# A change to a kernel

A Trainium2 kernel in Tile for eight cores. Each change is traced through the code before it is run; then its result is given, and at the end why.

## The inputs

From the reference program:

~~~python
kernel_name = 'mk_hybrid_d1_jaxref_r4_00306e'
~~~

The reference program's inputs, by name, type and shape, before any split over the cores:

~~~text
L0_attn_a_x: bfloat16 [1, 4096, 256]
L0_attn_a_Wq: bfloat16 [256, 256]
L0_attn_a_Wk: bfloat16 [256, 256]
L0_attn_a_Wv: bfloat16 [256, 256]
L0_attn_a_Wo: bfloat16 [256, 256]
L0_attn_a_bo: bfloat16 [256]
L0_attn_a_denom_bias: bfloat16 [1, 16, 1, 1]
L0_attn_b_q_proj_weight: bfloat16 [256, 256]
L0_attn_b_k_proj_weight: bfloat16 [256, 256]
L0_attn_b_v_proj_weight: bfloat16 [256, 256]
L0_attn_b_o_proj_weight: bfloat16 [256, 256]
L0_ffn_phi_w: bfloat16 [2048, 256]
L0_ffn_phi_b: bfloat16 [2048]
L0_ffn_expert_w: bfloat16 [64, 256, 256]
L0_ffn_expert_b: bfloat16 [64, 256]
~~~

## The kernel

This version passes the check below. Parts that the changes do not touch are left out, as marked.

~~~python
from contextlib import ExitStack
import concourse.bass as bass
from concourse import mybir
BF = mybir.dt.bfloat16
F32 = mybir.dt.float32
ACTF = mybir.ActivationFunctionType
# ... lines 7 to 13 stand in the diff
        "L0_attn_a_denom_bias": (None, m, None, None),
        "L0_ffn_expert_w": (m, None, None),
        "L0_ffn_expert_b": (m, None),
    }
def kernel(tc, ins, outs):
    nc = tc.nc
    V, S, G, PE, SP = nc.vector, nc.scalar, nc.gpsimd, nc.tensor, nc.sync
    out = outs[0]
    PSUM = bass.MemoryType.PSUM
    st = ExitStack()
    const = st.enter_context(tc.tile_pool(name="const", bufs=1))
    work = st.enter_context(tc.tile_pool(name="work", bufs=2))
    psS = st.enter_context(tc.tile_pool(name="psS", bufs=2, space=PSUM))
    psO = st.enter_context(tc.tile_pool(name="psO", bufs=1, space=PSUM))
    def exchange(dst, src, repeat=None, rearrange=None):
        with tc.collective(replica_groups=G8, shared_outs=[dst], sems=1) as cc:
            (recv,) = cc.sems
            inc = cc.remote_dma_broadcast_einops(
                dst, src, remote_sem=recv, repeat=repeat, rearrange=rearrange
            )
            cc.wait_inc(recv, inc, acquire=[dst])
    pid = SP.partition_id()
    x_sb = [const.tile([128, 256], F32, name="x_sb%d" % t) for t in range(4)]
    x_ld = [const.tile([128, 256], BF, name="x_ld%d" % t) for t in range(4)]
    xv = ins["L0_attn_a_x"][0].rearrange("(t r p) d -> t r p d", r=8, p=128)
    for t in range(4):
        SP.dma_start(out=x_ld[t][:], in_=xv[t, bass.ds(pid, 1)].rearrange("o p d -> (o p) d"))
    wn = {}
    for key, nm, eng in (
        ("qA", "L0_attn_a_Wq", S), ("kA", "L0_attn_a_Wk", S), ("vA", "L0_attn_a_Wv", S),
# ... lines 44 to 46 left out
    ):
        t_ = const.tile([128, 2, 256], BF, name="wn_" + key)
        eng.dma_start(out=t_[:], in_=ins[nm][:, :].rearrange("(o p) i -> p o i", p=128))
        wn[key] = t_
    phn = const.tile([128, 16, 256], BF, name="phn", tag="XTX")
    SP.dma_start(out=phn[:], in_=ins["L0_ffn_phi_w"][:, :].rearrange("(o p) i -> p o i", p=128))
    phb = const.tile([128, 2048], BF, name="phb")
    G.memset(phb[:], 0.0)
    SP.dma_start(out=phb[0:1, :], in_=ins["L0_ffn_phi_b"][:].partition_broadcast(1))
    ew = const.tile([128, 8, 2, 256], BF, name="ew")
    SP.dma_start(out=ew[:], in_=ins["L0_ffn_expert_w"][:, :, :].rearrange("n (k p) h -> p n k h", p=128))
    eb = const.tile([128, 2, 256], BF, name="eb")
# ... lines 59 to 61 left out
    bo = const.tile([128, 256], BF, name="bo")
    SP.dma_start(out=bo[:], in_=ins["L0_attn_a_bo"][:].partition_broadcast(128))
    db_ld = const.tile([128, 2], BF, name="db_ld")
    SP.dma_start(out=db_ld[:], in_=ins["L0_attn_a_denom_bias"][0, :, 0, 0].partition_broadcast(128))
    edb = const.tile([128, 2], F32, name="edb")
    def diag_fill(ap, pattern, base):
        G.affine_select(out=ap, in_=ap, pattern=pattern, compare_op=ALU.not_equal, fill=1.0,
                        base=base, channel_multiplier=1)
    ident = const.tile([128, 128], BF, name="ident")
    V.memset(ident[:], 0.0)
    diag_fill(ident[:], [[-1, 128]], 0)
    ones = const.tile([128, 128], BF, name="ones")
# ... lines 74 to 81 stand in the diff
    VA = [const.tile([128, 8, 2, 32], BF, name="VA%d" % t) for t in range(4)]
    U32 = mybir.dt.uint32
    for t in range(4):
        if t < 2:
            V.memset(QA[t][:].bitcast(U32), 0)
# ... lines 87 to 93 stand in the diff
    diag_fill(fold[:], [[-1, 64]], 0)
    diag_fill(fold[:], [[-1, 64]], -64)
    QT = [const.tile([128, 8, 128], BF, name="QT%d" % t) for t in range(4)]
    KT = [const.tile([128, 8, 128], BF, name="KT%d" % t) for t in range(4)]
    S.activation(out=edb[:], in_=db_ld[:], func=ACTF.Exp)
    WT = {a: const.tile([128, 2, 8, 3, 32], BF, name="WT" + a) for a in "AB"}
    WoT = {a: const.tile([32, 8, 256], BF, name="WoT" + a) for a in "AB"}
    phT = const.tile([128, 2, 2048], BF, name="phT")
    misc = dict(tag="misc")
    def prep_qkv(a):
        for qi, q in enumerate("qkv"):
            w = wn[q + a]
            ps = psO.tile([128, 2, 256], BF, name="wps", **misc)
            for i in range(2):
# ... lines 108 to 113 stand in the diff
            ps = psO.tile([32, 4, 256], BF, name="wps2", **misc)
            for r in range(4):
                for o in range(2):
# ... lines 117 to 122 stand in the diff
                ps = psO.tile([128, 1024], BF, name="wps3", **misc)
# ... lines 124 to 163 stand in the diff
        for T in range(8):
            for h in range(2):
                rows = slice(32 * h, 32 * h + 16)
                nk = 8 * t + T + 1
                mxs = work.tile([128, 9], F32, name="mxs")
                n = 0
                for k0 in range(0, nk, 4):
                    w = min(4, nk - k0)
                    ps = psS.tile([128, 512], F32, name="rmp", tag="sps")
                    PE.matmul(ps[:, 0:w * 128], lhsT=QT[t][rows, T],
                              rhs=KT[k0 // 8][rows, k0 % 8:k0 % 8 + w].rearrange("p t c -> p (t c)"),
                              start=True, stop=True)
                    if k0 + w == nk:
                        d = slice((w - 1) * 128, w * 128)
                        V.tensor_tensor(out=ps[:, d], in0=ps[:, d], in1=neg[:], op=ALU.add)
                    V.tensor_reduce(out=mxs[:, n:n + 1], in_=ps[:, 0:w * 128], axis=AX.X, op=ALU.max)
                    n += 1
                m = work.tile([128, 1], F32, name="mrow")
                hi = work.tile([128, 2], BF, name="mhi")
                V.tensor_reduce(out=m[:], in_=mxs[:, 0:n], axis=AX.X, op=ALU.max)
                V.tensor_scalar(out=hi[:, 0:1], in0=m[:], scalar1=-1.0, scalar2=None, op0=ALU.mult)
                V.scalar_tensor_tensor(out=hi[:, 1:2], in0=m[:], scalar=-1.0, in1=hi[:, 0:1],
                                       op0=ALU.mult, op1=ALU.subtract)
                for u in range(2):
                    V.tensor_copy(out=QAv[:, T, u, h, 16:18], in_=hi[:])
    def build(a, t):
        QAv = QA[t][:].rearrange("p T (u h c) -> p T u h c", u=2, h=2)
        KAv = KA[t][:].rearrange("p T (u h c) -> p T u h c", u=2, h=2)
        Rq = RX[t][:, :, 0:32].rearrange("p T (h c) -> p T h c", c=16)
# ... lines 193 to 214 stand in the diff
    TOT = CHK[:, 128:192].rearrange("p (j k) -> p j k", j=8)
# ... lines 216 to 330 stand in the diff
            if j % 2 == 0:
# ... lines 332 to 358 stand in the diff
    xns = {}
    ys = []
    xTs = {}
    def logits(ps, xT, q):
# ... lines 363 to 411 stand in the diff
        S.activation(out=E[t][:, q * 512:(q + 1) * 512], in_=lt[:], func=ACTF.Exp)
        mq = work.tile([128, 32], F32, name="mq")
        V.tensor_reduce(out=mq[:], in_=ps[:].rearrange("p (n k) -> p k n", k=32), axis=AX.X, op=ALU.max)
        if q == 0:
            mcs[t] = work.tile([128, 32], F32, name="mc")
            V.tensor_copy(out=mcs[t][:], in_=mq[:])
        else:
            V.tensor_tensor(out=mcs[t][:], in0=mcs[t][:], in1=mq[:], op=ALU.max)
    def shifted_exp_c(t, dst):
# ... lines 421 to 476 stand in the diff
        for u in range(2):
            V.bn_stats(out=stats[:, u], in_=xt[:, u])
            V.bn_aggr(out=mv[:, u], in_=stats[:, u])
        V.tensor_scalar(out=rstd[:], in0=mv[:, :, 1], scalar1=1e-5, scalar2=None, op0=ALU.add)
        G.tensor_tensor(out=rstd[:], in0=rstd[:], in1=mhalf[:, 0:2], op=ALU.pow)
        for u in range(2):
            V.tensor_scalar(out=xt[:, u], in0=xt[:, u], scalar1=mv[:, u, 0:1], scalar2=rstd[:, u:u + 1],
                            op0=ALU.subtract, op1=ALU.mult)
        thb = work.tile([128, 2, 256], BF, name="thb", bufs=1)
        S.activation(out=thb[:], in_=xt[:], func=ACTF.Tanh)
        tp = psO.tile([128, 2, 256], BF, name="thp", **misc)
        for i in range(2):
            for u in range(2):
                PE.transpose(tp[:, i, u * 128:(u + 1) * 128], thb[:, u, i * 128:(i + 1) * 128], ident[:])
        thT = work.tile([128, 2, 256], BF, name="thT", bufs=1)
        V.tensor_copy(out=thT[:], in_=tp[:])
        yp = psS.tile([128, 2, 256], F32, name="yp", tag="sps")
        for n in range(8):
            for i in range(2):
                PE.matmul(yp[32 * (n % 4):32 * (n % 4) + 32, n // 4], lhsT=thT[:, i, n * 32:(n + 1) * 32],
                          rhs=ew[:, n, i], start=(i == 0), stop=(i == 1), skip_group_check=True)
        yb = work.tile([128, 514], BF, name="yb", bufs=1)
        if a == "B":
# ... lines 500 to 502 left out
        V.tensor_tensor(out=yb[:, 0:512], in0=yp[:].rearrange("p u d -> p (u d)"), in1=eb[:].rearrange("p u d -> p (u d)"), op=ALU.add)
        YR = const.tile([128, 8, 514], BF, name="YR", tag="XR")
        exchange(YR[:], yb[:], repeat="R p f -> S p R f")
        ys.append(YR)
    def in_range(yb):
        ok = work.tile([128, 960], BF, name="ok", tag="s1", bufs=1)
        V.tensor_scalar(out=ok[:], in0=CHK[:], scalar1=1e35, scalar2=None, op0=ALU.is_le)
        V.scalar_tensor_tensor(out=ok[:], in0=CHK[:], scalar=1e-30, in1=ok[:], op0=ALU.is_ge, op1=ALU.mult)
        okm = work.tile([128, 1], BF, name="okm")
        V.tensor_reduce(out=okm[:], in_=ok[:], axis=AX.X, op=ALU.min)
        V.tensor_scalar(out=yb[:, 512:514], in0=okm[:].broadcast_to([128, 2]), scalar1=0.5, scalar2=None,
                        op0=ALU.is_lt)
    def out_of_range():
        ps = psO.tile([128, 8], F32, name="flp", **misc)
        PE.matmul(ps[:], lhsT=ones[:], rhs=ys[-1][:, :, 512], start=True, stop=True)
        fl = work.tile([128, 1], F32, name="fl")
        V.tensor_reduce(out=fl[:], in_=ps[:], axis=AX.X, op=ALU.add)
# ... lines 520 to 564 stand in the diff
    bad = out_of_range()
    slow = True
    E = [const.tile([128, 2048], BF, name="E%d" % t) for t in range(4)]
    D[0:3] = E[0:3]
    with tc.If(bad > 0):
        network()
    st.close()
~~~

## The check

Each version is built for the chip and then run in the instruction-level simulator with its race detector on. The run must end, and the outputs must be finite and agree with the reference within bounds. A version can fail by a data race, a semaphore race, a deadlock, NaN or inf, wrong values, a read of memory that it has not written, or a refusal by the build. The simulator fills memory that was never written with NaN and refuses most reads of bytes that still belong to an earlier tile. Tile gives a tile its slot at its first write; tiles of one tag take their slots in the order in which the code first writes them, while other ready work may be reordered; a deadlock over slots is found when the kernel is built.

## Change 1, to the kernel above

~~~diff
--- before.py
+++ after.py
@@ -7,7 +7,6 @@
 ALU = mybir.AluOpType
 AX = mybir.AxisListType
 G8 = [list(range(8))]
-DIAG = [(0, 0, 512, 0), (1, 512, 384, 128), (3, 896, 128, 384), (2, 1024, 256, 256)]
 def input_shard_spec():
     m = ("core_a", "core_b", "hbm")
     return {
@@ -74,8 +73,9 @@
     V.memset(ones[:], 1.0)
     mhalf = const.tile([128, 4], F32, name="mhalf")
     V.memset(mhalf[:], -0.5)
-    tri = const.tile([128, 128], BF, name="tri")
-    G.affine_select(out=tri[:], in_=ones[:], pattern=[[1, 128]], compare_op=ALU.is_ge, fill=0.0,
+    tri = const.tile([128, 4, 128], BF, name="tri")
+    V.memset(tri[:], 0.0)
+    G.affine_select(out=tri[:], in_=tri[:], pattern=[[0, 4], [1, 128]], compare_op=ALU.is_ge, fill=-1e30,
                     base=0, channel_multiplier=-1)
     QA = [const.tile([128, 8, 128], BF, name="QA%d" % t) for t in range(2)] * 2
     KA = [const.tile([128, 8, 128], BF, name="KA%d" % t) for t in range(2)] * 2
@@ -87,7 +87,7 @@
             V.memset(KA[t][:].bitcast(U32), 0)
             for u in range(4):
                 V.memset(KA[t][:, :, 32 * u + 16:32 * u + 18], 1.0)
-        G.memset(VA[t][:], 0.0)
+        V.memset(VA[t][:].bitcast(U32), 0)
         G.memset(VA[t][:, :, :, 16:17], 1.0)
     fold = const.tile([128, 64], BF, name="fold")
     G.memset(fold[:], 0.0)
@@ -108,6 +108,7 @@
                 for o in range(2):
                     PE.transpose(ps[:, i, o * 128:(o + 1) * 128], w[:, o, i * 128:(i + 1) * 128], ident[:])
             V.tensor_copy(out=WT[a][:, :, :, qi, :], in_=ps[:].rearrange("p i (s c) -> p i s c", c=32))
+            yield 1
     def prep_o(a):
         w = wn["o" + a]
         for rr in range(2):
@@ -117,6 +118,7 @@
                     PE.transpose(ps[:, r, o * 128:(o + 1) * 128],
                                  w[:, o, (rr * 4 + r) * 32:(rr * 4 + r) * 32 + 32], ident[:])
             V.tensor_copy(out=WoT[a][:, rr * 4:rr * 4 + 4, :], in_=ps[:])
+            yield 1
     def prep_phi():
         for i in range(2):
             for h in range(2):
@@ -124,40 +126,57 @@
                 for o in range(8):
                     PE.transpose(ps[:, o * 128:(o + 1) * 128], phn[:, h * 8 + o, i * 128:(i + 1) * 128], ident[:])
                 V.tensor_copy(out=phT[:, i, h * 1024:(h + 1) * 1024], in_=ps[:])
-    def ln_tile(t, xin):
+                yield 1
+    def ln_stats(xin):
         stats = work.tile([128, 6], F32, name="stats")
         mv = work.tile([128, 2], F32, name="mv")
         rstd = work.tile([128, 1], F32, name="rstd")
-        xn = work.tile([128, 256], BF, name="xn%d" % t, bufs=1)
         V.bn_stats(out=stats[:], in_=xin)
         V.bn_aggr(out=mv[:], in_=stats[:])
         V.tensor_scalar(out=rstd[:], in0=mv[:, 1:2], scalar1=1e-5, scalar2=None, op0=ALU.add)
         G.tensor_tensor(out=rstd[:], in0=rstd[:], in1=mhalf[:, 0:1], op=ALU.pow)
+        return mv, rstd
+    def ln_norm(t, xin, st_):
+        mv, rstd = st_
+        xn = work.tile([128, 256], BF, name="xn%d" % t, bufs=1)
         V.tensor_scalar(out=xn[:], in0=xin, scalar1=mv[:, 0:1], scalar2=rstd[:],
                         op0=ALU.subtract, op1=ALU.mult)
-        ps = psO.tile([128, 2, 128], BF, name="xtp", **misc)
+        return xn
+    def ln_turn(t, xn, ps):
         for i in range(2):
             PE.transpose(ps[:, i], xn[:, i * 128:(i + 1) * 128], ident[:])
         xT = work.tile([128, 2, 128], BF, name="xT%d" % t, bufs=1)
         V.tensor_copy(out=xT[:], in_=ps[:])
-        return xn, xT
-    RX = [const.tile([128, 8, 96], BF, name="RX%d" % t) for t in range(4)]
-    def qkv_tile(a, t, xT):
-        TX = work.tile([128, 8, 96], BF, name="TX")
+        return xT
+    RX0 = const.tile([128, 8, 96], BF, name="RX0")
+    RX1 = const.tile([128, 8, 3, 96], BF, name="RX1")
+    RX = [RX0[:]] + [RX1[:, :, i] for i in range(3)]
+    def front(a, t, TXt):
+        ps = psS.tile([128, 1536], F32, name="sps")
+        xin = x_ld[t][:]
+        if a == "B":
+            combine_mm(t, ps[:, 0:256])
+            V.tensor_tensor(out=x_sb[t][:], in0=x_sb[t][:], in1=ps[:, 0:256], op=ALU.add)
+            xin = x_sb[t][:]
+        xn = ln_norm(t, xin, ln_stats(xin))
+        xT = ln_turn(t, xn, ps[:, 256:384].bitcast(BF).rearrange("p (i c) -> p i c", i=2))
         for hf in range(2):
-            ps = psO.tile([128, 384], F32, name="qkvps", **misc)
+            o = ps[:, 512 * (1 + hf):512 * (1 + hf) + 384]
             for i in range(2):
-                PE.matmul(ps[:], lhsT=xT[:, i], rhs=WT[a][:, i, 4 * hf:4 * hf + 4].rearrange("p s q c -> p (s q c)"),
+                PE.matmul(o, lhsT=xT[:, i], rhs=WT[a][:, i, 4 * hf:4 * hf + 4].rearrange("p s q c -> p (s q c)"),
                           start=(i == 0), stop=(i == 1))
-            V.tensor_copy(out=TX[:, 4 * hf:4 * hf + 4, :], in_=ps[:].rearrange("p (s c) -> p s c", c=96))
-        exchange(RX[t][:], TX[:], rearrange="R p S f -> S p R f")
+            dst = TXt[:, 4 * hf:4 * hf + 4, :]
+            if hf:
+                S.copy(out=dst, in_=o.rearrange("p (s c) -> p s c", c=96))
+            else:
+                V.tensor_copy(out=dst, in_=o.rearrange("p (s c) -> p s c", c=96))
     def turn(src, dst, t):
         ps = psO.tile([128, 8, 128], BF, name="btp", **misc)
         for u in range(8):
             PE.transpose(ps[:, u], src[t][:, u], ident[:])
         V.tensor_copy(out=dst[t][:], in_=ps[:])
     def row_max(t, QAv):
-        neg = work.tile([128, 128], F32, name="neg", tag="lt", bufs=1)
+        neg = work.tile([128, 128], F32, name="neg", tag="xt", bufs=1)
         V.memset(neg[:], 0.0)
         G.affine_select(out=neg[:], in_=neg[:], pattern=[[-1, 128]], compare_op=ALU.is_ge, fill=-1e30,
                         base=0, channel_multiplier=1)
@@ -193,22 +212,29 @@
         Rk = RX[t][:, :, 32:64].rearrange("p T (h c) -> p T h c", c=16)
         Rv = RX[t][:, :, 64:96].rearrange("p T (h c) -> p T h c", c=16)
         for u in range(2):
-            V.tensor_copy(out=KAv[:, :, u, :, 0:16], in_=Rk)
-            V.tensor_copy(out=QAv[:, :, u, :, 0:16], in_=Rq)
+            (V if t == 0 else G).tensor_copy(out=KAv[:, :, u, :, 0:16], in_=Rk)
+        for u in range(2):
+            if t == 0:
+                S.copy(out=QAv[:, :, u, :, 0:16], in_=Rq)
+            else:
+                G.tensor_copy(out=QAv[:, :, u, :, 0:16], in_=Rq)
+        G.tensor_copy(out=VA[t][:, :, :, 0:16], in_=Rv)
         if a == "B" and not slow:
-            own = work.tile([128, 8, 2, 16], F32, name="own", bufs=1)
+            own = work.tile([128, 8, 2, 16], F32, name="own", tag="thb", bufs=1)
             V.tensor_tensor(out=own[:], in0=Rq, in1=Rk, op=ALU.mult)
             owns = work.tile([128, 8, 2], F32, name="owns", bufs=1)
             V.tensor_reduce(out=owns[:], in_=own[:], axis=AX.X, op=ALU.add)
             for u in range(2):
                 V.tensor_scalar(out=QAv[:, :, u, :, 16], in0=owns[:], scalar1=-1.0, scalar2=-240.0,
                                 op0=ALU.mult, op1=ALU.add)
+        yield 2
         turn(KA, KT, t)
+        yield 1
         turn(QA, QT, t)
-        V.tensor_copy(out=VA[t][:, :, :, 0:16], in_=Rv)
         if slow:
             row_max(t, QAv)
             turn(QA, QT, t)
+        yield 1
     OS = {}
     CHK = const.tile([128, 960], F32, name="CHK")
     DEN = CHK[:, 0:128].rearrange("p (a j k) -> p a j k", a=2, j=8)
@@ -216,115 +242,183 @@
     SD = CHK[:, 192:704].rearrange("p (a t n) -> p a t n", a=2, t=4)
     SC = CHK[:, 704:960].rearrange("p (a t n) -> p a t n", a=2, t=4)
     slow = False
-    def attention(a, hooks_before, hooks_after):
+    queue = []
+    named = {}
+    clock = [0]
+    def push(gen, name=None, front=False):
+        ent = [gen, clock[0]]
+        if front:
+            queue.insert(0, ent)
+        else:
+            queue.append(ent)
+        if name is not None:
+            named[name] = ent
+    def drain(name):
+        ent = named.pop(name, None)
+        if ent is not None and ent in queue:
+            for _ in ent[0]:
+                pass
+            if ent in queue:
+                queue.remove(ent)
+    def tick(n):
+        clock[0] += 1
+        for _ in range(n):
+            for ent in list(queue):
+                if ent[1] <= clock[0]:
+                    try:
+                        ent[1] = clock[0] + (next(ent[0]) or 1)
+                    except StopIteration:
+                        if ent in queue:
+                            queue.remove(ent)
+                    break
+    def attention(a):
         ai = "AB".index(a)
         flat = []
         for j in range(8):
+            flat.append(("D1", j, 0, None))
+            flat.append(("D2", j, 1, None))
             units = [(u % 2, u // 2) for u in range(8 * j)]
             for gi, b in enumerate(range(0, len(units), 3)):
-                flat.append(("off", j, gi, units[b:b + 3]))
-            for h in range(2):
-                flat.append(("diag", j, h, None))
-        acc = {}
-        def q_ap(g, j, lo):
-            r0 = 4 * (j % 2) + lo // 128
-            return QT[j // 2][32 * g:32 * g + 18, r0:4 * (j % 2) + 4].rearrange("p t c -> p (t c)")
+                grp = sorted(units[b:b + 3], key=lambda u: (u[1], u[0]))
+                if gi % 2 and len(grp) > 1:
+                    grp = grp[1:2] + grp[0:1] + grp[2:]
+                flat.append(("off", j, gi, grp))
+            if len(units) > 0:
+                flat[-1] = ("last",) + flat[-1][1:]
+        def q_ap(g, j, lo, hi=4):
+            r0 = 4 * (j % 2)
+            return QT[j // 2][32 * g:32 * g + 18, r0 + lo:r0 + hi].rearrange("p t c -> p (t c)")
         def k_ap(g, kt):
             return KT[kt // 8][32 * g:32 * g + 18, kt % 8]
+        def pieces(kind):
+            if kind == "D1":
+                return ([(h, d, 512 * h + 128 * d, 128, d, d + 1) for d in range(4) for h in range(2)]
+                        + [(h, 1, 1024 + 256 * h, 256, 2, 4) for h in range(2)])
+            return [(h, d, 512 * h + off, w, lo, 4) for d, off, w, lo in ((0, 0, 384, 1), (2, 384, 128, 3))
+                    for h in range(2)]
         def do_qk(gr):
             kind, j, gi, units = gr
             ps = psS.tile([128, 1536], F32, name="sps")
-            if kind == "off":
+            if kind in ("off", "last"):
                 for i, (h, kt) in enumerate(units):
                     g = (2 * kt + h) % 4
                     PE.matmul(ps[:, i * 512:(i + 1) * 512], lhsT=k_ap(g, kt), rhs=q_ap(g, j, 0), start=True, stop=True)
             else:
-                for d, off, w, lo in DIAG:
-                    g = gi + 2 * (d % 2)
-                    PE.matmul(ps[:, off:off + w], lhsT=k_ap(g, 4 * j + d), rhs=q_ap(g, j, lo), start=True, stop=True)
+                for h, d, off, w, lo, hi in pieces(kind):
+                    g = h + 2 * (d // 2 if lo == hi - 1 and kind == "D1" else d % 2)
+                    PE.matmul(ps[:, off:off + w], lhsT=k_ap(g, 4 * j + d), rhs=q_ap(g, j, lo, hi), start=True,
+                              stop=(kind == "D2" or w != 128), skip_group_check=True)
+                if kind == "D1":
+                    for h in range(2):
+                        PE.matmul(ps[:, 512 * h:512 * h + 512], lhsT=ident[:], rhs=tri[:].rearrange("p d c -> p (d c)"),
+                                  start=False, stop=True, skip_group_check=True)
             return ps
         def vmax(o, i0, i1):
             V.tensor_tensor(out=o, in0=i0, in1=i1, op=ALU.max)
         def do_exp(gr, ps):
             kind, j, gi, units = gr
-            n = 512 * len(units) if kind == "off" else 1280
-            pt = work.tile([128, 1536], BF, name="pt", bufs=3)
+            n = {"D1": 1536, "D2": 1024}.get(kind) or 512 * len(units)
+            pt = work.tile([128, 1536], BF, name="pt", bufs=5)
             S.activation(out=pt[:, 0:n], in_=ps[:, 0:n], func=ACTF.Exp, scale=0.25)
-            if kind == "diag":
-                for d, off, w, lo in DIAG:
-                    if a == "A":
-                        G.affine_select(out=pt[:, off:off + 128], in_=pt[:, off:off + 128], pattern=[[1, 128]],
-                                        compare_op=ALU.is_ge, fill=0.0, base=0, channel_multiplier=-1)
+            return pt
+        M, held, acc = {}, {}, {}
+        def do_max(gr, pt):
+            kind, j, gi, units = gr
+            if kind == "D1":
+                M[j] = work.tile([128, 2, 512], BF, name="M")
+                held["D1"] = pt
+                held["A"] = held["B"] = None
+                acc.clear()
+                return
+            m = M[j]
+            if kind == "D2":
+                d1 = held.pop("D1")
+                t1 = d1[:, 0:1024].rearrange("p (h q) -> p h q", h=2)
+                d2 = pt[:, 0:1024].rearrange("p (h q) -> p h q", h=2)
+                vmax(m[:, :, 128:512], t1[:, :, 128:512], d2[:, :, 0:384])
+                V.tensor_copy(out=m[:, :, 0:128], in_=t1[:, :, 0:128])
+                vmax(m[:, :, 256:512], m[:, :, 256:512], d1[:, 1024:1536].rearrange("p (h q) -> p h q", h=2))
+                vmax(m[:, :, 384:512], m[:, :, 384:512], d2[:, :, 384:512])
+                return
+            ty = "AB"[gi % 2]
+            hs = [h for h, _ in units]
+            n = 512 * len(hs)
+            if ty not in acc:
+                if held[ty] is None:
+                    held[ty] = (pt, hs)
+                else:
+                    p0, hs0 = held[ty]
+                    held[ty] = None
+                    t_ = work.tile([128, 1536], BF, name="acc" + ty, bufs=1)
+                    acc[ty] = (t_, hs0)
+                    if hs == hs0[:len(hs)]:
+                        vmax(t_[:, 0:n], p0[:, 0:n], pt[:, 0:n])
+                        if len(hs) < len(hs0):
+                            V.tensor_copy(out=t_[:, n:1536], in_=p0[:, n:1536])
                     else:
-                        V.tensor_tensor(out=pt[:, off:off + 128], in0=pt[:, off:off + 128], in1=tri[:], op=ALU.mult)
-            if a == "A":
-                if kind == "off":
-                    key = (j, "g%d" % (gi % 2))
-                    if key not in acc:
-                        acc[key] = (work.tile([128, 1536], BF, name="acc" + key[1]), n)
-                        V.tensor_copy(out=acc[key][0][:, 0:n], in_=pt[:, 0:n])
-                    else:
-                        vmax(acc[key][0][:, 0:n], acc[key][0][:, 0:n], pt[:, 0:n])
+                        V.tensor_copy(out=t_[:], in_=p0[:])
+                        o = 512 * hs0.index(hs[0])
+                        vmax(t_[:, o:o + 512], t_[:, o:o + 512], pt[:, 0:512])
+            else:
+                t_, hs0 = acc[ty]
+                if hs == hs0[:len(hs)]:
+                    vmax(t_[:, 0:n], t_[:, 0:n], pt[:, 0:n])
                 else:
-                    h = gi
-                    m = work.tile([128, 512], BF, name="mx%d" % h)
-                    acc[(j, h)] = m
-                    if j == 0:
-                        V.tensor_copy(out=m[:], in_=pt[:, 0:512])
-                        srcs = []
-                    else:
-                        srcs = []
-                        for gt in range(2):
-                            if (j, "g%d" % gt) in acc:
-                                tl, w_ = acc[(j, "g%d" % gt)]
-                                for i in range(w_ // 512):
-                                    if (gt + i) % 2 == h:
-                                        srcs.append(tl[:, i * 512:(i + 1) * 512])
-                        vmax(m[:], pt[:, 0:512], srcs.pop())
-                    for s_ in srcs:
-                        vmax(m[:], m[:], s_)
-                    for d, off, w, lo in DIAG[1:]:
-                        vmax(m[:, lo:512], m[:, lo:512], pt[:, off:off + w])
-            return pt
+                    assert len(hs) == 1
+                    o = 512 * hs0.index(hs[0])
+                    vmax(t_[:, o:o + 512], t_[:, o:o + 512], pt[:, 0:512])
+            if kind == "last":
+                mf = m[:].rearrange("p h q -> p (h q)")
+                for ty in "AB":
+                    src = acc.get(ty) or held[ty]
+                    if src is None:
+                        continue
+                    t_, hs = src
+                    assert hs[0:2] == [0, 1]
+                    vmax(mf, mf, t_[:, 0:1024])
+                    if len(hs) > 2:
+                        vmax(m[:, hs[2]], m[:, hs[2]], t_[:, 1024:1536])
         def do_pv(gr, pt, ops, started):
             kind, j, gi, units = gr
-            if kind == "off":
-                lst = [((2 * kt + h) % 4, h, kt, i * 512, 512, 0) for i, (h, kt) in enumerate(units)]
+            if kind in ("off", "last"):
+                lst = [((2 * kt + h) % 4, h, kt, i * 512, 512, 0, 4) for i, (h, kt) in enumerate(units)]
             else:
-                lst = [(gi + (2 * (d % 2) if j > 0 else 0), gi, 4 * j + d, off, w, lo) for d, off, w, lo in DIAG]
-            for g, h, kt, off, w, lo in lst:
-                PE.matmul(ops[32 * g:32 * g + 32, lo:512], lhsT=VA[kt // 8][:, kt % 8, h], rhs=pt[:, off:off + w],
-                          start=g not in started, stop=True, skip_group_check=True)
-                started.add(g)
-        def finish(j, ops):
+                lst = [(h, h, 4 * j + d, off, w, lo, hi) for h, d, off, w, lo, hi in pieces(kind)]
+            for g, h, kt, off, w, lo, hi in lst:
+                first = g not in started if w == 512 else kind == "D1" and w == 128
+                PE.matmul(ops[32 * g:32 * g + 32, 128 * lo:128 * hi], lhsT=VA[kt // 8][:, kt % 8, h],
+                          rhs=pt[:, off:off + w], start=first, stop=True, skip_group_check=True)
+                if w == 512 or kind == "D2":
+                    started.add(g)
+        def finish(j, osb):
             rows = 64 if j == 0 else 128
-            osb = work.tile([128, 512], BF, name="osb")
-            V.tensor_copy(out=osb[0:rows], in_=ops[0:rows])
             fps = psO.tile([128, 4, 2, 32], F32, name="fps", **misc)
             for t in range(4):
                 PE.matmul(fps[:, t], lhsT=osb[0:rows, t * 128:(t + 1) * 128], rhs=fold[0:rows], start=True, stop=True)
             on = work.tile([128, 4, 2, 32], F32, name="on")
             V.tensor_copy(out=on[:], in_=fps[:])
             den = DEN[:, ai, j].rearrange("p (t h) -> p t h", h=2)
+            G.tensor_copy(out=den, in_=on[:, :, :, 16])
             rden = work.tile([128, 4, 2], F32, name="rden")
-            V.tensor_copy(out=den, in_=on[:, :, :, 16])
             if a == "A":
+                yield 1
                 mps = psO.tile([128, 2, 4, 128], BF, name="mps", **misc)
                 for h in range(2):
                     for t in range(4):
-                        PE.transpose(mps[:, h, t], acc[(j, h)][:, t * 128:(t + 1) * 128], ident[:])
+                        PE.transpose(mps[:, h, t], M[j][:, h, t * 128:(t + 1) * 128], ident[:])
                 pm = work.tile([128, 2, 4], F32, name="pm")
                 V.tensor_reduce(out=pm[:], in_=mps[:], axis=AX.X, op=ALU.max)
+                tot = TOT[:, j].rearrange("p (t h) -> p t h", h=2)
                 for h in range(2):
-                    V.scalar_tensor_tensor(out=rden[:, :, h], in0=pm[:, h], scalar=edb[:, h:h + 1],
-                                           in1=den[:, :, h], op0=ALU.mult, op1=ALU.add)
-                V.tensor_copy(out=TOT[:, j].rearrange("p (t h) -> p t h", h=2), in_=rden[:])
-                V.reciprocal(out=rden[:], in_=rden[:])
+                    V.scalar_tensor_tensor(out=tot[:, :, h], in0=pm[:, h], scalar=edb[:, h:h + 1],
+                                           in1=on[:, :, h, 16], op0=ALU.mult, op1=ALU.add)
+                V.reciprocal(out=rden[:], in_=tot)
             else:
-                V.reciprocal(out=rden[:], in_=den)
+                V.reciprocal(out=rden[:], in_=on[:, :, :, 16])
             ob = work.tile([128, 4, 2, 16], BF, name="ob")
             V.tensor_tensor(out=ob[:], in0=on[:, :, :, 0:16],
                             in1=rden[:].unsqueeze(3).broadcast_to([128, 4, 2, 16]), op=ALU.mult)
+            yield 2
             tps = psO.tile([32, 4, 128], BF, name="tps", **misc)
             for t in range(4):
                 PE.transpose(tps[:, t], ob[:, t].rearrange("p h c -> p (h c)"), ident[:])
@@ -332,27 +426,45 @@
                 OS[j // 2] = work.tile([32, 8, 128], BF, name="OS")
             V.tensor_copy(out=OS[j // 2][:, 4 * (j % 2):4 * (j % 2) + 4], in_=tps[:])
         pss = {}
-        done_hooks = set()
         def qk(i):
-            j = flat[i][1]
-            if j not in done_hooks:
-                done_hooks.add(j)
-                hooks_before(j)
+            t = flat[i][1] // 2
+            drain(("build", t))
             pss[i] = do_qk(flat[i])
         qk(0)
         qk(1)
         ops, started = None, None
         for i, gr in enumerate(flat):
+            kind, j = gr[0:2]
             pt = do_exp(gr, pss.pop(i))
             if i + 2 < len(flat):
                 qk(i + 2)
             if ops is None:
                 ops, started = psO.tile([128, 512], F32, name="ops"), set()
             do_pv(gr, pt, ops, started)
-            if gr[0] == "diag" and gr[2] == 1:
-                finish(gr[1], ops)
+            end = kind == "last" or kind == "D2" and j == 0
+            if end:
+                rows = 64 if j == 0 else 128
+                osb = work.tile([128, 512], BF, name="osb")
+                V.tensor_copy(out=osb[0:rows], in_=ops[0:rows])
                 ops = None
-                hooks_after(gr[1])
+            if a == "A":
+                do_max(gr, pt)
+            if end:
+                if j >= 2:
+                    drain(("finish", j - 2))
+                drain(("finish", j - 1))
+                push(finish(j, osb), ("finish", j), front=True)
+                if j % 2:
+                    if j < 7:
+                        push(post(a, j // 2), ("post", j // 2))
+                        if j == 5:
+                            push(early(a), "early")
+            tick(2 if len(queue) > 1 else 1)
+        drain(("finish", 7))
+        while queue:
+            for _ in queue[0][0]:
+                pass
+            queue.pop(0)
     E = [const.tile([128, 2048], BF, name="E%d" % t) for t in range(4)]
     D = E[0:3] + [const.tile([128, 2048], BF, name="D3")]
     CT = const.tile([128, 16, 4, 128], BF, name="CT")
@@ -363,49 +475,121 @@
         for i in range(2):
             PE.matmul(ps[:], lhsT=xT[:, i], rhs=phT[:, i, q * 512:(q + 1) * 512], start=(i == 0), stop=False)
         PE.matmul(ps[:], lhsT=ones[:], rhs=phb[:, q * 512:(q + 1) * 512], start=False, stop=True)
+    def project(a, t, OT, ps):
+        for r in range(8):
+            PE.matmul(ps, lhsT=OT[:, r], rhs=WoT[a][:, r], start=(r == 0), stop=(r == 7))
+        V.tensor_tensor(out=x_sb[t][:], in0=x_sb[t][:], in1=ps, op=ALU.add)
+    def spread(t):
+        OT = work.tile([32, 8, 128], BF, name="OT")
+        exchange(OT[:], OS[t][:], rearrange="R p S f -> S p R f")
+        return OT
+    def expo(t, q, ps):
+        if slow:
+            shifted_exp(t, q, ps)
+        else:
+            S.activation(out=E[t][:, q * 512:(q + 1) * 512], in_=ps, func=ACTF.Exp)
     def post(a, t):
         ai = "AB".index(a)
-        late = t == 3
-        OT = work.tile([32, 8, 128], BF, name="OT")
-        exchange(OT[:], OS[t][:], rearrange="R p S f -> S p R f")
+        drain(("prep_o", a))
+        OT = spread(t)
+        yield 5
         ps = psO.tile([128, 256], F32, name="opps", **misc)
-        for r in range(8):
-            PE.matmul(ps[:], lhsT=OT[:, r], rhs=WoT[a][:, r], start=(r == 0), stop=(r == 7))
-        if a == "A":
-            V.tensor_tensor(out=x_sb[t][:], in0=x_ld[t][:], in1=ps[:], op=ALU.add)
-            V.tensor_tensor(out=x_sb[t][:], in0=x_sb[t][:], in1=bo[:], op=ALU.add)
-        else:
-            V.tensor_tensor(out=x_sb[t][:], in0=x_sb[t][:], in1=ps[:], op=ALU.add)
-        xn, xT = ln_tile(t, x_sb[t][:])
-        xns[t] = xn
-        xTs[t] = xT
+        project(a, t, OT, ps[:])
+        st_ = ln_stats(x_sb[t][:])
+        yield 2
+        xns[t] = xn = ln_norm(t, x_sb[t][:], st_)
+        yield 1
+        xTs[t] = ln_turn(t, xn, psO.tile([128, 2, 128], BF, name="xtp", **misc))
+        drain("prep_phi")
+        yield 1
         for q in range(4):
-            if late:
-                ps = psS.tile([128, 512], F32, name="lps", tag="sps")
-            else:
-                ps = psO.tile([128, 512], F32, name="lps2", **misc)
-            logits(ps, xT, q)
-            if slow:
-                shifted_exp(t, q, ps)
-            else:
-                S.activation(out=E[t][:, q * 512:(q + 1) * 512], in_=ps[:], func=ACTF.Exp)
+            ps = psO.tile([128, 512], F32, name="lps2", **misc)
+            logits(ps, xTs[t], q)
+            expo(t, q, ps[:])
+            yield 1
+        yield 1
+        Ev = E[t][:].rearrange("p (n k) -> p n k", k=32)
         with nc.allow_low_precision("softmax sums"):
-            Ev = E[t][:].rearrange("p (n k) -> p n k", k=32)
+            c2 = sums_c(t, G)
             s1 = work.tile([128, 64, 16], BF, name="s1", bufs=1)
-            V.tensor_tensor(out=s1[:], in0=Ev[:, :, 0:16], in1=Ev[:, :, 16:32], op=ALU.add)
+            G.tensor_tensor(out=s1[:], in0=Ev[:, :, 0:16], in1=Ev[:, :, 16:32], op=ALU.add)
             s2 = work.tile([128, 64, 8], BF, name="s2", bufs=1)
-            V.tensor_tensor(out=s2[:], in0=s1[:, :, 0:8], in1=s1[:, :, 8:16], op=ALU.add)
+            G.tensor_tensor(out=s2[:], in0=s1[:, :, 0:8], in1=s1[:, :, 8:16], op=ALU.add)
+            yield 4
+            scale_c(ai, t, c2, G)
+            yield 3
             V.tensor_reduce(out=SD[:, ai, t], in_=s2[:], axis=AX.X, op=ALU.add)
             rsd = work.tile([128, 64], F32, name="rsd")
             V.reciprocal(out=rsd[:], in_=SD[:, ai, t])
-            if not late:
-                post_c(a, t)
-            V.tensor_tensor(out=D[t][:].rearrange("p (n k) -> p n k", k=32), in0=Ev,
+            G.tensor_tensor(out=D[t][:].rearrange("p (n k) -> p n k", k=32), in0=Ev,
                             in1=rsd[:].unsqueeze(2).broadcast_to([128, 64, 32]), op=ALU.mult)
+        yield 2
+        for h in range(2):
+            turn_c(t, h)
+            yield 1
+    def post_last(a):
+        ai = "AB".index(a)
+        t = 3
+        OT = spread(t)
+        ps = psO.tile([128, 256], F32, name="opps", **misc)
+        project(a, t, OT, ps[:])
+        xns[t] = xn = ln_norm(t, x_sb[t][:], ln_stats(x_sb[t][:]))
+        xTs[t] = ln_turn(t, xn, psO.tile([128, 2, 128], BF, name="xtp", **misc))
+        lp = psS.tile([128, 1536], F32, name="sps")
+        XT_ = const.tile([128, 8, 512], BF, name="XT_", tag="XTX")
+        Ev = E[t][:].rearrange("p (n k) -> p n k", k=32)
+        Dv = D[t][:].rearrange("p (n k) -> p n k", k=32)
+        rsd = work.tile([128, 64], F32, name="rsd")
+        for q in range(4):
+            ps = lp[:, 512 * q:512 * q + 512] if q < 3 else psO.tile([128, 512], F32, name="lps2", **misc)[:]
+            logits(ps, xTs[t], q)
+            expo(t, q, ps)
+        xp = None
+        for q in range(4):
+            e = slice(16 * q, 16 * q + 16)
+            V.tensor_reduce(out=SD[:, ai, t, e], in_=Ev[:, e], axis=AX.X, op=ALU.add)
+            V.reciprocal(out=rsd[:, e], in_=SD[:, ai, t, e])
+            V.tensor_tensor(out=Dv[:, e], in0=Ev[:, e], in1=rsd[:, e].unsqueeze(2).broadcast_to([128, 16, 32]),
+                            op=ALU.mult)
+            for s_ in (2 * q, 2 * q + 1):
+                if s_ % 3 == 0:
+                    xp = psS.tile([128, 1536], F32, name="sps")
+                o = xp[:, 512 * (s_ % 3):512 * (s_ % 3) + 512]
+                for u in range(2):
+                    c = 2 * s_ + u
+                    PE.matmul(o[:, 256 * u:256 * u + 256], lhsT=D[t][:, c * 128:(c + 1) * 128], rhs=xn[:],
+                              start=True, stop=True, skip_group_check=True)
+                S.copy(out=XT_[:, s_], in_=o)
+        XR = const.tile([128, 8, 512], BF, name="XR", tag="XR")
+        exchange(XR[:], XT_[:], rearrange="R p S f -> S p R f")
+        return XR
+    xe = const.tile([128, 512], F32, name="xe")
+    def early(a):
+        for t in range(3):
+            drain(("post", t))
+        XT_ = const.tile([128, 8, 512], BF, name="XT_", tag="XTX")
+        XR = const.tile([128, 8, 512], BF, name="XR", tag="XR")
+        yield 2
+        for s_ in range(8):
+            ps = psO.tile([128, 2, 256], F32, name="xps", **misc)
+            for u in range(2):
+                c = 2 * s_ + u
+                for t in range(3):
+                    PE.matmul(ps[:, u], lhsT=D[t][:, c * 128:(c + 1) * 128], rhs=xns[t][:], start=(t == 0), stop=(t == 2))
+            V.tensor_copy(out=XT_[:, s_], in_=ps[:].rearrange("p u d -> p (u d)"))
+            yield 1
+        exchange(XR[:], XT_[:], rearrange="R p S f -> S p R f")
+        yield 5
+        ps = psO.tile([128, 512], F32, name="xes", **misc)
+        for r in range(8):
+            PE.matmul(ps[:], lhsT=ident[:], rhs=XR[:, r], start=(r == 0), stop=(r == 7))
+            if r == 3:
+                yield 1
+        V.tensor_copy(out=xe[:], in_=ps[:])
     mcs = {}
     def shifted_exp(t, q, ps):
         md = work.tile([128, 16], F32, name="md")
-        lt = work.tile([128, 512], F32, name="lt", bufs=1)
+        lt = work.tile([128, 512], F32, name="lt", tag="xt", bufs=1)
         V.tensor_reduce(out=md[:], in_=ps[:].rearrange("p (n k) -> p n k", k=32), axis=AX.X, op=ALU.max)
         V.tensor_tensor(out=lt[:].rearrange("p (n k) -> p n k", k=32), in0=ps[:].rearrange("p (n k) -> p n k", k=32),
                         in1=md[:].unsqueeze(2).broadcast_to([128, 16, 32]), op=ALU.subtract)
@@ -421,56 +605,49 @@
         for q in range(4):
             ps = psO.tile([128, 512], F32, name="lps2", **misc)
             logits(ps, xTs[t], q)
-            lt = work.tile([128, 512], F32, name="lt", bufs=1)
+            lt = work.tile([128, 512], F32, name="lt", tag="xt", bufs=1)
             V.tensor_tensor(out=lt[:].rearrange("p (n k) -> p n k", k=32),
                             in0=ps[:].rearrange("p (n k) -> p n k", k=32),
                             in1=mcs[t][:].unsqueeze(1).broadcast_to([128, 16, 32]), op=ALU.subtract)
             S.activation(out=dst[:, q * 512:(q + 1) * 512], in_=lt[:], func=ACTF.Exp)
-    def post_c(a, t):
-        ai = "AB".index(a)
+    cn = {}
+    def sums_c(t, eng):
+        Cn = cn[t] = work.tile([128, 2048], BF, name="Cn", bufs=1)
+        Ec = E[t]
+        if slow:
+            Ec = Cn
+            shifted_exp_c(t, Cn)
+        c1 = work.tile([128, 1024], BF, name="c1", tag="s1", bufs=1)
+        eng.tensor_tensor(out=c1[:], in0=Ec[:, 0:1024], in1=Ec[:, 1024:2048], op=ALU.add)
+        c2 = work.tile([128, 512], BF, name="c2", bufs=1)
+        eng.tensor_tensor(out=c2[:], in0=c1[:, 0:512], in1=c1[:, 512:1024], op=ALU.add)
+        return c2
+    def scale_c(ai, t, c2, eng):
+        V.tensor_reduce(out=SC[:, ai, t], in_=c2[:].rearrange("p (n k) -> p k n", k=32), axis=AX.X, op=ALU.add)
+        rsc = work.tile([128, 32], BF, name="rsc")
+        V.reciprocal(out=rsc[:], in_=SC[:, ai, t])
+        eng.tensor_tensor(
+            out=cn[t][:].rearrange("p (n k) -> p n k", k=32),
+            in0=(cn[t] if slow else E[t])[:].rearrange("p (n k) -> p n k", k=32),
+            in1=rsc[:].unsqueeze(1).broadcast_to([128, 64, 32]), op=ALU.mult)
+    def turn_c(t, h):
+        ps = psO.tile([128, 8, 128], BF, name="ctp", **misc)
+        for c in range(8):
+            PE.transpose(ps[:, c], cn[t][:, (8 * h + c) * 128:(8 * h + c + 1) * 128], ident[:])
+        V.tensor_copy(out=CT[:, 8 * h:8 * h + 8, t], in_=ps[:])
+    def post_c_last(a):
         with nc.allow_low_precision("softmax sums"):
-            Cn = work.tile([128, 2048], BF, name="Cn", bufs=1)
-            Ec = E[t]
-            if slow:
-                Ec = Cn
-                shifted_exp_c(t, Cn)
-            c1 = work.tile([128, 1024], BF, name="c1", bufs=1)
-            V.tensor_tensor(out=c1[:], in0=Ec[:, 0:1024], in1=Ec[:, 1024:2048], op=ALU.add)
-            c2 = work.tile([128, 512], BF, name="c2", bufs=1)
-            V.tensor_tensor(out=c2[:], in0=c1[:, 0:512], in1=c1[:, 512:1024], op=ALU.add)
-            V.tensor_reduce(out=SC[:, ai, t], in_=c2[:].rearrange("p (n k) -> p k n", k=32), axis=AX.X, op=ALU.add)
-            rsc = work.tile([128, 32], BF, name="rsc")
-            V.reciprocal(out=rsc[:], in_=SC[:, ai, t])
-            (V if t == 3 else G).tensor_tensor(
-                out=Cn[:].rearrange("p (n k) -> p n k", k=32),
-                in0=Ec[:].rearrange("p (n k) -> p n k", k=32),
-                in1=rsc[:].unsqueeze(1).broadcast_to([128, 64, 32]), op=ALU.mult)
+            scale_c("AB".index(a), 3, sums_c(3, V), V)
         for h in range(2):
-            ps = psO.tile([128, 8, 128], BF, name="ctp", **misc)
-            for c in range(8):
-                PE.transpose(ps[:, c], Cn[:, (8 * h + c) * 128:(8 * h + c + 1) * 128], ident[:])
-            V.tensor_copy(out=CT[:, 8 * h:8 * h + 8, t], in_=ps[:])
-    def experts():
-        XT_ = const.tile([128, 8, 512], BF, name="XT_", tag="XTX")
-        XR = const.tile([128, 8, 512], BF, name="XR", tag="XR")
-        for s in range(8):
-            ps = psS.tile([128, 2, 256], F32, name="xps", tag="sps")
-            for u in range(2):
-                c = 2 * s + u
-                for t in range(4):
-                    PE.matmul(ps[:, u], lhsT=D[t][:, c * 128:(c + 1) * 128], rhs=xns[t][:], start=(t == 0), stop=(t == 3))
-            if s % 2:
-                V.tensor_copy(out=XT_[:, s], in_=ps[:].rearrange("p u d -> p (u d)"))
-            else:
-                S.copy(out=XT_[:, s], in_=ps[:].rearrange("p u d -> p (u d)"))
-        exchange(XR[:], XT_[:], rearrange="R p S f -> S p R f")
-        return XR
+            turn_c(3, h)
     def experts2(a, XR):
         sp = psS.tile([128, 2, 256], F32, name="sp", tag="sps")
         for r in range(8):
             PE.matmul(sp[:].rearrange("p u d -> p (u d)"), lhsT=ident[:], rhs=XR[:, r], start=(r == 0), stop=(r == 7))
         xt = work.tile([128, 2, 256], F32, name="xt", bufs=1)
-        V.tensor_scalar(out=xt[:], in0=sp[:], scalar1=-33000.0, scalar2=65000.0, op0=ALU.max, op1=ALU.min)
+        V.tensor_tensor(out=xt[:].rearrange("p u d -> p (u d)"), in0=sp[:].rearrange("p u d -> p (u d)"), in1=xe[:],
+                        op=ALU.add)
+        V.tensor_scalar(out=xt[:], in0=xt[:], scalar1=-33000.0, scalar2=65000.0, op0=ALU.max, op1=ALU.min)
         stats = work.tile([128, 2, 6], F32, name="stats2")
         mv = work.tile([128, 2, 2], F32, name="mv2")
         rstd = work.tile([128, 2], F32, name="rstd2")
@@ -520,45 +697,46 @@
         fi = work.tile([128, 1], mybir.dt.int32, name="fi")
         V.tensor_copy(out=fi[:], in_=fl[:])
         return nc.values_load(fi[0:1, 0:1], min_val=0, max_val=1024)
-    def combine(t, dst):
+    def combine_mm(t, ps):
         Y = ys[-1][:, :, 0:512].rearrange("p r (u d) -> p r u d", u=2)
-        ps = psS.tile([128, 256], F32, name="cps", tag="sps")
         for c in range(16):
-            PE.matmul(ps[:], lhsT=CT[:, c, t], rhs=Y[:, c // 2, c % 2], start=(c == 0), stop=(c == 15))
-        V.tensor_tensor(out=dst, in0=x_sb[t][:], in1=ps[:], op=ALU.add)
-    def enter(a, t):
-        if a == "B":
-            combine(t, x_sb[t][:])
-        _, xT = ln_tile(t, x_ld[t][:] if a == "A" else x_sb[t][:])
-        qkv_tile(a, t, xT)
-        build(a, t)
+            PE.matmul(ps, lhsT=CT[:, c, t], rhs=Y[:, c // 2, c % 2], start=(c == 0), stop=(c == 15))
     def network():
         for a in "AB":
+            if a == "A":
+                if not slow:
+                    for _ in prep_qkv("A"):
+                        pass
+                for t in range(4):
+                    G.tensor_tensor(out=x_sb[t][:], in0=x_ld[t][:], in1=bo[:], op=ALU.add)
+            TX0 = work.tile([128, 8, 96], BF, name="TX0", bufs=1)
+            TX1 = work.tile([128, 8, 3, 96], BF, name="TX1", bufs=1)
+            front(a, 0, TX0[:])
+            exchange(RX0[:], TX0[:], rearrange="R p S f -> S p R f")
+            for t in range(1, 4):
+                front(a, t, TX1[:, :, t - 1])
+            for _ in build(a, 0):
+                pass
+            exchange(RX1[:].rearrange("p r t f -> p r (t f)"), TX1[:].rearrange("p r t f -> p r (t f)"),
+                     rearrange="R p S f -> S p R f")
+            for t in range(1, 4):
+                push(build(a, t), ("build", t))
             if a == "A" and not slow:
-                prep_qkv("A")
-            enter(a, 0)
-            def before(j, a=a):
-                if 1 <= j <= 3:
-                    enter(a, j)
-            def after(j, a=a):
-                if a == "A" and not slow:
-                    if j == 0:
-                        prep_o("A")
-                        prep_phi()
-                    if j == 3:
-                        prep_qkv("B")
-                        prep_o("B")
-                if j % 2:
-                    post(a, j // 2)
-            attention(a, before, after)
-            XR = experts()
-            post_c(a, 3)
+                push(prep_o("A"), ("prep_o", "A"))
+                push(prep_phi(), "prep_phi")
+                push(prep_qkv("B"))
+                push(prep_o("B"))
+            attention(a)
+            XR = post_last(a)
+            post_c_last(a)
             experts2(a, XR)
         ov = out[0].rearrange("(t r p) d -> t p r d", r=8, p=128)
         for t in range(4):
             FO = const.tile([128, 8, 256], BF, name="FO%d" % t, tag="E%d" % t)
             fo = work.tile([128, 256], BF, name="fo")
-            combine(t, fo[:])
+            ps = psS.tile([128, 256], F32, name="cps", tag="sps")
+            combine_mm(t, ps[:])
+            V.tensor_tensor(out=fo[:], in0=x_sb[t][:], in1=ps[:], op=ALU.add)
             exchange(FO[:], fo[:], repeat="R p f -> S p R f")
             (SP, S)[t % 2].dma_start(out=ov[t], in_=FO[:])
     network()
~~~

### Trace

1. Hunks in order.
 - `DIAG` goes; `tri` becomes [128, 4, 128] BF holding 0 or -1e30; `VA` is zeroed through U32 on Vector.
 - `prep_*` become generators. `ln_tile` splits into `ln_stats`, `ln_norm`, `ln_turn`. `front` replaces `qkv_tile`, using a three-bank `sps` tile. `RX` becomes `RX0` plus slices of `RX1`; `neg` moves to tag `xt`.
 - `build` yields; copies go to GpSimd and Scalar; `own` takes tag `thb`.
 - `attention` gets a work queue, D1/D2 diagonal groups for both heads, a mask added by matmul in PSUM, `pt` with bufs=5, `M`, `accA`/`accB`, and `finish` as a generator.
 - `post`, `post_last`, `early` (tags `XTX`, `XR`, `misc`), `xe`, and split C-softmax functions.
 - `combine_mm` and a rewritten `network`.

2. PSUM space. `sps` is 1536 fp32 = 6144 bytes = 3 banks, times 2 bufs = 6. In `psO`, `misc` is one bank and `ops` one. The sum is 8 of 8 banks, so it fits.

3. `front`. `combine_mm` uses columns 0:256 of bank 0, and the transposes use 256:384 seen as 256 bf16, which is [128, 2, 128]. Does a transpose clobber an open sum? For B, the `V.tensor_tensor` reading `ps[:, 0:256]` feeds `xn`, hence the transposes, so the sum is finished. The q/k/v outputs 512:896 and 1024:1408 each stay within one bank. `TX1` is fully written by t=1..3 before its exchange.

4. Mask operand. `tri[p, d, c]` keeps 0 where c - p >= 0 and takes -1e30 elsewhere. With `lhsT=ident`, the product is `tri` itself: keys on partitions, queries on columns. The sign and orientation are right, provided the product is added to the scores.

5. D1 in `do_qk`. `pieces("D1")` gives, for d = 0..3 and h = 0, 1, an output at 512*h + 128*d of width 128, all with `start=True`. For h = 0 these are columns 0:128, 128:256, 256:384, 384:512: four matmuls into one 2 KiB bank (512 fp32), each over all 128 partitions. Then comes `PE.matmul(ps[:, 512 * h:512 * h + 512], lhsT=ident[:], ... start=False`. Are the bits of all 512 columns set at that point?
 The Trainium skill's PSUM page says that a first-matmul flag clears the written-bits of the whole 2 KiB bank on the quadrants written, leaving the data, and that a matmul without the flag overwrites where the bit is clear.
 By hand for bank 0: d=0 sets 0:128. d=1 clears the bank and sets 128:256. d=2 clears it and sets 256:384. d=3 clears it and sets 384:512. TensorE matmuls complete in order, so this is the state met by the mask matmul.
 It therefore adds on 384:512 only and overwrites 0:384 with plain 0 or -1e30. Scores for d = 0, 1, 2 are lost. After exp with scale 0.25 those blocks hold 1 or 0, whatever Q and K are. Bank 1 (h = 1) goes the same way. `skip_group_check=True` only names a check to skip; it changes no flags.

6. D1 and D2 in `do_pv`. `first = g not in started if w == 512 else kind == "D1" and w == 128`. For h = 0 (g = 0, rows 0:32 of `ops`), the four 128-wide pieces each start, so after d=3 only 384:512 has its bits. The 256-wide piece (d=1, columns 256:512) has start False: it overwrites 256:384, dropping the d=2 diagonal product, and adds on 384:512.
 Now 256:512 are set. D2's 384-wide piece on columns 128:512 then overwrites 128:256, dropping the d=1 diagonal product there, and adds elsewhere. Columns 0:128 still have clear bits. For j=0 nothing follows them, so the d=0 product survives. For j>=1 the first later 512-wide matmul with g=0 has start False, since D2 put g in `started`, and overwrites 0:128. The same holds for g=1. This is a second, independent loss.

7. Do these losses stay finite? The column that gives the denominator is made by the same matmuls from exp values of at least 0. In j=0 the surviving blocks include masked ones, so the denominator there stays positive. Fully written banks also leave no unwritten read: columns 0:512 of `ps` are all written, and so is 1024:1536. For D2, 0:384 and 384:512 per head are written, so `ps[:, 0:1024]` is covered.

8. Max path. Groups of three have heads 0,1,0 for even gi, and after the swap 0,1,1 for odd gi. At j=1 the sizes are 3,3,2; the last, [0,1], matches the prefix and `t_[:, n:1536]` is copied from `p0`. At j=2, gi=5 has only h=1, offset 512. At j=7, gi=18 is [0,1]. Both asserts hold. Held `pt` tiles are read at most two groups later, under five slots.

9. Slots of `M` and `osb` (bufs=2). `drain(("finish", j - 1))` runs at the end of j, before group j+1 is processed, so the older `M` is released before its slot is wanted.

10. `early` holds `misc` tile `xes` over `yield 1` after r=3. Can `finish(6)` claim `misc` in between? If c is the clock at the end of j=5, `early` starts at c+1, its eight steps run c+3..c+10, the exchange is at c+11, the first half of `xes` at c+16 and the rest at c+17. Eighteen groups of j=6 put `finish(6)` after that. By this count no overlap arises there.

11. Tags `XTX` and `XR`. In `early`, `XT_` is reached after `drain(("post", t))`, and `post` drains `prep_phi`, so reads of `phn` precede it in the code. `YR` of A is last read by `front` for B, before B's `XR`. This ordering forms no cycle.

12. Operands. The new GpSimd work (`KAv`, `VA`, `den`, softmax sums) has SBUF operands only; PSUM reads remain on Vector and Scalar. That is legal for GpSimd.

13. Weighing. The builder, race and slot checks followed show nothing earlier. Steps 5 and 6 are certain on every schedule, because matmul order on TensorE fixes the bits. Scores of three diagonal blocks in four are replaced by the mask, and partial P·V sums are dropped, in both heads and both attention layers. The forecast is finite outputs that miss the reference. The doubt left is whether the simulator clears bits over the whole bank.

Verdict before the run: it gives wrong values (chance of passing: 24 in 100).

### Result

The version failed with a data race.

~~~text
concourse.bass_interp.WorkerRaceCondition: Worker process crashed during simulation: 1 (exit code 1), 2 (exit code 1), 4 (exit code 1), 5 (exit code 1), 7 (exit code 1), 8 (exit code 1)
Worker 1 raised bass_rust.PsumBankConflict: PSUM bank conflict (core 0): PE WRITE(sps_369) and the earlier PE WRITE(sps_369) both use PSUM bank 0, partitions 0-31, and nothing orders them: the earlier instruction is PE instruction #110 and engine PE is only synchronized with PE instructions through #104. PSUM collision: two Tensor Engine matmuls from different row tiles (stationary operands at SBUF partitions 0 and 64, tiling mode 32x128) write the same PSUM bank quadrant (partitions 0-127 and 0-127) without ordering. The PE array runs different row tiles of one tiling mode concurrently; on tr [cut]
Prior Instruction I-372 :  PE Matmult out=[dt.float32@sps_369_set+128:[[1536, 128], [1, 128]]] in=[dt.bfloat16@QT0_207_set+128:[[1024, 18], [1, 128]], dt.bfloat16@KT0_211_set+128:[[1024, 18], [1, 128]]] start_tensor_calc=True stop_tensor_calc=False tile_size=(32, 128) tile_position=(0, 0) ldweights=False  layer=timed_kernel
Current Instruction I-374 :  PE Matmult out=[dt.float32@sps_369_set+256:[[1536, 128], [1, 128]]] in=[dt.bfloat16@QT0_207_set+65792:[[1024, 18], [1, 128]], dt.bfloat16@KT0_211_set+65792:[[1024, 18], [1, 128]]] start_tensor_calc=True stop_tensor_calc=False tile_size=(32, 128) tile_position=(64, 0) ldweights=False  layer=timed_kernel
Prior Instruction Traceback:
File "kernel.py", line 742, in kernel
network()
File "kernel.py", line 729, in network
attention(a)
File "kernel.py", line 433, in attention
qk(0)
File "kernel.py", line 432, in qk
pss[i] = do_qk(flat[i])
~~~

## Trying a fix

The cut message names `sps_369`, bank 0: I-372 at column 128 from row tile 0, I-374 at column 256 from row tile 64. In `do_qk`, `d // 2` gives head 0's d=1 piece g=0 and its d=2 piece g=2, and nothing orders those row tiles. Bank 1 repeats this with 32 and 96. The 256-wide pieces put g=2 and g=3 together in bank 2. A repair needs one row tile per bank. A head owns rows g=h and h+2 only, so head 1's 256-wide piece must move to D2's free third bank, with `do_exp` and `do_max` following. Steps 5 and 6 give the lost sums: the mask must start each bank once, P·V each quadrant once. Also, `post` can send `OS` before `finish(2t+1)` fills its second half, so it must drain that first.

~~~diff
--- before.py
+++ after.py
@@ -294,7 +294,7 @@
             if kind == "D1":
                 return ([(h, d, 512 * h + 128 * d, 128, d, d + 1) for d in range(4) for h in range(2)]
-                        + [(h, 1, 1024 + 256 * h, 256, 2, 4) for h in range(2)])
-            return [(h, d, 512 * h + off, w, lo, 4) for d, off, w, lo in ((0, 0, 384, 1), (2, 384, 128, 3))
-                    for h in range(2)]
+                        + [(0, 1, 1024, 256, 2, 4)])
+            return ([(h, d, 512 * h + off, w, lo, 4) for d, off, w, lo in ((0, 0, 384, 1), (2, 384, 128, 3))
+                     for h in range(2)] + [(1, 1, 1024, 256, 2, 4)])
         def do_qk(gr):
             kind, j, gi, units = gr
@@ -305,12 +305,12 @@
                     PE.matmul(ps[:, i * 512:(i + 1) * 512], lhsT=k_ap(g, kt), rhs=q_ap(g, j, 0), start=True, stop=True)
             else:
-                for h, d, off, w, lo, hi in pieces(kind):
-                    g = h + 2 * (d // 2 if lo == hi - 1 and kind == "D1" else d % 2)
-                    PE.matmul(ps[:, off:off + w], lhsT=k_ap(g, 4 * j + d), rhs=q_ap(g, j, lo, hi), start=True,
-                              stop=(kind == "D2" or w != 128), skip_group_check=True)
                 if kind == "D1":
                     for h in range(2):
                         PE.matmul(ps[:, 512 * h:512 * h + 512], lhsT=ident[:], rhs=tri[:].rearrange("p d c -> p (d c)"),
-                                  start=False, stop=True, skip_group_check=True)
+                                  start=True, stop=True, skip_group_check=True)
+                for h, d, off, w, lo, hi in pieces(kind):
+                    g = h + 2 * (d % 2 if w == 256 else 0)
+                    PE.matmul(ps[:, off:off + w], lhsT=k_ap(g, 4 * j + d), rhs=q_ap(g, j, lo, hi),
+                              start=(kind == "D2" or w != 128), stop=True, skip_group_check=True)
             return ps
         def vmax(o, i0, i1):
@@ -318,5 +318,5 @@
         def do_exp(gr, ps):
             kind, j, gi, units = gr
-            n = {"D1": 1536, "D2": 1024}.get(kind) or 512 * len(units)
+            n = 1280 if kind in ("D1", "D2") else 512 * len(units)
             pt = work.tile([128, 1536], BF, name="pt", bufs=5)
             S.activation(out=pt[:, 0:n], in_=ps[:, 0:n], func=ACTF.Exp, scale=0.25)
@@ -338,5 +338,6 @@
                 vmax(m[:, :, 128:512], t1[:, :, 128:512], d2[:, :, 0:384])
                 V.tensor_copy(out=m[:, :, 0:128], in_=t1[:, :, 0:128])
-                vmax(m[:, :, 256:512], m[:, :, 256:512], d1[:, 1024:1536].rearrange("p (h q) -> p h q", h=2))
+                vmax(m[:, 0, 256:512], m[:, 0, 256:512], d1[:, 1024:1280])
+                vmax(m[:, 1, 256:512], m[:, 1, 256:512], pt[:, 1024:1280])
                 vmax(m[:, :, 384:512], m[:, :, 384:512], d2[:, :, 384:512])
                 return
@@ -386,9 +387,8 @@
                 lst = [(h, h, 4 * j + d, off, w, lo, hi) for h, d, off, w, lo, hi in pieces(kind)]
             for g, h, kt, off, w, lo, hi in lst:
-                first = g not in started if w == 512 else kind == "D1" and w == 128
+                first = g not in started
                 PE.matmul(ops[32 * g:32 * g + 32, 128 * lo:128 * hi], lhsT=VA[kt // 8][:, kt % 8, h],
                           rhs=pt[:, off:off + w], start=first, stop=True, skip_group_check=True)
-                if w == 512 or kind == "D2":
-                    started.add(g)
+                started.add(g)
         def finish(j, osb):
             rows = 64 if j == 0 else 128
@@ -492,4 +492,5 @@
         ai = "AB".index(a)
         drain(("prep_o", a))
+        drain(("finish", 2 * t + 1))
         OT = spread(t)
         yield 5
~~~

Banks 0 and 1 now take scores from row tiles 0 and 32 only, and bank 2 from 64 in D1 and 96 in D2. Both groups fill and read exactly 1280 columns, within three banks. The mask and each quadrant's first P·V product start once. Remaining risks are the switch from the full-row mask to 32-row tiles in one bank, the `xes` tile held across a yield while `finish(6)` asks for `misc`, and another hidden slot cycle. Chance of passing: 63 in 100.

The patched version gave wrong values.

~~~text
AssertionError: relative error 5.227475e-02 > 2e-2
assert 0.05227474712504581 < 0.02
~~~

### A second try, on top of the first

The row-tile conflict is gone and the run ends, so another fault that it hid now shows: a relative error of 0.0523 against 0.02. `QA` and `KA` hold two tiles each, repeated by `* 2`, so t=1 and t=3 share them. `build` fills them, then yields before `turn(KA, KT, t)` and `turn(QA, QT, t)`. At tick 1 the queue starts builds 1 and 2, each waiting until tick 3. At tick 2 `finish(0)` goes first and build 3 second, which refills `KA[1]` and `QA[1]`. Build 1 then turns the data of t=3 into `KT[1]` and `QT[1]`, in both layers. Tile keeps code order for accesses to these shared tiles, so no race shows. A repair must finish build t-2 before build t writes. Draining it inside `build` covers every schedule; build 0 already runs whole.

~~~diff
--- before.py
+++ after.py
@@ -207,4 +207,6 @@
                     V.tensor_copy(out=QAv[:, T, u, h, 16:18], in_=hi[:])
     def build(a, t):
+        if t >= 2:
+            drain(("build", t - 2))
         QAv = QA[t][:].rearrange("p T (u h c) -> p T u h c", u=2, h=2)
         KAv = KA[t][:].rearrange("p T (u h c) -> p T u h c", u=2, h=2)
~~~

Build 3 now exhausts build 1 before writing the shared tiles, so `KT[1]` and `QT[1]` hold t=1. Build 2 finds no name for build 0 and goes on. By tick 17 of layer A the queue is back on its former timetable, so slot use should change little and no cycle is expected. What remains is the chance that some other numerical slip adds to the same error, since a single total was reported. Chance of passing: 84 in 100.

The patched version passed the check.

The run confirms both tries' edits together; none of the first try's hunks ran alone, so the `finish` drain in `post` and the start flags are not proven singly, and the version was not run on a chip. The patch cures the fault. It gives up the interleaving of builds 1 and 3, which share `KA[1]` and `QA[1]`, and some spreading of `finish` over ticks. Two sentences of the tries need mending. One row tile per bank is one repair; an ordering between the two row tiles would also have met the rule. And `prep_o("B")` ends at tick 16 instead of tick 19 in layer A, so `post(0)` starts at tick 17 as before, but the whole queue matches its former timetable only from tick 20.

## Why change 1 failed

The Trainium skill's PSUM page has the rule behind the first failure: different row tiles may not write one bank at the same time, and software must order them. The starting kernel's removed `DIAG` kept to it: d=1 and d=3 shared the second bank on g = gi + 2, and d=0 and d=2 each had their own bank. A run on a chip would be harmed, since the page reports error 1004 for such writes at 4 or more columns, and these are 128 wide.

The wrong values that followed rest on another rule. Tile orders accesses to a shared tile as the code issues them, so it protects the sequence that the generators produce, right or wrong. Data must be turned before the code refills its tile. Before the change, `enter` ran each `build` to its end, without yields, before the next. On a chip that overwrite would give wrong values too.

The trace in hindsight. Step 5 stood on the faulty loop but listed only columns and start flags; it never evaluated `g`. It took "TensorE matmuls complete in order" as enough, but that order does not keep matmuls of different row tiles from running, and writing one bank, at the same time. Step 13 then said the race checks "show nothing earlier", but no step had checked row tiles.

Step 1 noted that `build` yields, yet no step followed `QA` and `KA`, made with `* 2`, through the queue. Putting the first three ticks beside builds 1 and 3 shows the overwrite. Nor did a step ask whether `finish(2t+1)` has filled `OS[t]` when `post` sends it.

Step 10's clock count is also unsupported: `tick` advances at most two queue entries, and `early` stands behind others.

The written-bit faults of steps 5 and 6 do follow from the PSUM page, but the first run stopped before showing them, and no run tested them alone. The patched version has neither: the mask starts each masked score bank once, and P·V starts only where `g not in started`.

To carry over. When a change regroups small-K matmuls into shared PSUM banks, list for each bank the start partition of every stationary operand as well as the columns and start flags; two row tiles of one tiling mode in one bank and quadrant need an ordering between them. When a change turns helpers into interleaved generators, list the tiles they share across each yield.
